# A change to a kernel

A Trainium2 kernel in raw Bass. Each change is traced through the code before it is run; then its result is given, and at the end why.

## The inputs

From the reference program:

~~~python
kernel_name = 'mk_decoder_preln_d1_seqx_r4_457c2c'
~~~

The reference program's inputs, by name, type and shape:

~~~text
x: float32 [4, 512, 512]
itok_BxS_13_99985: int32 [4, 512]
ctx_2048: float32 [4, 512, 512]
L0_attn_w_qkv: float32 [512, 6144]
L0_attn_w_gates: float32 [512, 16]
L0_attn_w_out: float32 [2048, 512]
L0_ffn_gate_w: float32 [8, 512]
L0_ffn_expert_gate: float32 [8, 352, 512]
L0_ffn_expert_up: float32 [8, 352, 512]
L0_ffn_expert_down: float32 [8, 512, 352]
L0_ffn_shared_gate: float32 [704, 512]
L0_ffn_shared_up: float32 [704, 512]
L0_ffn_shared_down: float32 [512, 704]
~~~

## The kernel

This version passes the check below. Parts that the changes do not touch are left out, as marked.

~~~python
from contextlib import ExitStack
import concourse.bass as bass
from concourse import mybir
F32 = mybir.dt.float32
F32R = mybir.dt.float32r
ALU = mybir.AluOpType
ACT = mybir.ActivationFunctionType
P = 128
BATCH, SEQ, D = 4, 512, 512
T = BATCH * SEQ
KC = D // P
TILES = T // P
TB = SEQ // P
HEADS, DH = 16, 128
SOFTCAP = 50.0
SCALE = DH ** -0.5
EPS = 1e-5
PCOLS = sum(SEQ - P * j for j in range(TB))
BLOCK = 32
POFF = {0: 0, 1: SEQ, 3: 2 * SEQ - P, 2: 2 * SEQ}
VOCAB, TOKEN_EXPERTS = 25000, 4
IDS_PER_EXPERT = VOCAB // TOKEN_EXPERTS
PT = TILES // 2
XTILES = TILES + TOKEN_EXPERTS - 1
XBEFORE = (TILES - TB) - (TOKEN_EXPERTS - 1)
XEARLY = TILES - TB + TOKEN_EXPERTS
CLASSES = 3 * TOKEN_EXPERTS
FULL_STEPS = 3
EARLY_FROM, LATE_FROM = 6, 12
LATE = 3
EXPERTS, TOPK, INNER = 8, 2, 352
SHARED = 2 * INNER
ETILES = TOPK * T // P + EXPERTS - 1
ETABLE = ETILES + ETILES % 2
IC = -(-INNER // P)
SC = -(-SHARED // P)
GROUPS = HEADS // TB
U = HEADS * BATCH
CT_COLS = TOKEN_EXPERTS * KC * D
SH_COLS, SH_REST = D, SHARED - D
SH_WIDTH = 2 * D + -(-(2 * SH_REST + EXPERTS) // 64) * 64
SH_UP_COLS, SH_DOWN_COLS = KC * SH_WIDTH, SC * D
UP, DOWN = KC * 2 * INNER, IC * D
EXP_AT = CT_COLS + SH_UP_COLS + SH_DOWN_COLS
PRE_JOBS, PRE_JOB = 34, 1536
PRE_COLS = PRE_JOBS * PRE_JOB
assert PRE_COLS >= EXP_AT + EXPERTS * (UP + DOWN)
def build(nc, x, token_ids, wqk_in, wv_in, wgates, wo_in, pre, out):
    with ExitStack() as ctx:
        I32, U32 = mybir.dt.int32, mybir.dt.uint32
        SBUF0, ALIGN = 16512, 64
        OPERANDS, OPERAND_ALIGN = 192, 256
        class Region:
            def __init__(self, start):
                self.at = start
            def __call__(self, name, shape, dt=F32):
                size = 4
                for n in shape[1:]:
                    size *= n
                if dt == F32R:
                    self.at += (OPERANDS - self.at) % OPERAND_ALIGN
                t = nc.alloc_sbuf_tensor_at(name, shape, dt, offset=self.at)
                self.at += -(-size // ALIGN) * ALIGN
                return t
        def sem(name):
            return ctx.enter_context(nc.semaphore(name))
        bank = [ctx.enter_context(nc.psum_tensor(f"bank{i}", [P, 512], F32)) for i in range(8)]
        sb = Region(SBUF0)
        resid = sb("resid", [P, TILES, D])
        ident = sb("ident", [P, P])
        earlier = sb("earlier", [P, P])
        ones = sb("ones", [P, P])
        neghalf = sb("neghalf", [P, TB])
        iota = sb("iota", [P, P])
        token = sb("token", [P, TOPK, TILES])
        spare = sb("spare", [P, 1])
        stats = sb("stats", [P, TB, 6])
        meanvar = sb("meanvar", [P, TB, 2])
        vareps = sb("vareps", [P, TB])
        rstd = sb("rstd", [P, TB])
        ids = sb("ids", [P, TILES], I32)
        slot_x = sb("slot_x", [P, TILES], U32)
        expert_x = sb("expert_x", [P, XTILES], I32)
        rows_at = sb.at
        rows = sb("rows", [P, TB, D])
        xT_odd = Region(rows_at)("xT_odd", [P, 2, KC, P], F32R)
        first_region = sb.at
        store = sb("store", [P, TOKEN_EXPERTS, 2, KC, D], F32R)
        ct_hi, ct_lo = store[:, :, 0], store[:, :, 1]
        xnT = [(store[:, at, 0], store[:, at, 1]) for at in (0, 2)]
        wv = store[:, 3]
        wv_hi, wv_lo = wv[:, 0], wv[:, 1]
        sb = Region(first_region)
        x3_late = sb("x3_late", [P, PT, D])
        routing_at = sb.at
        weights_at = first_region + 4 * TILES * D
        sb = Region(weights_at)
        expert_w = sb("expert_w", [P, 2, 2 * (UP + DOWN)], F32R)
        second_region = weights_at + 4 * 2 * (UP + DOWN)
        sb = Region(second_region)
        sh_up_hi = sb("sh_up_hi", [P, KC, SH_WIDTH], F32R)
        sh_up_lo = sb("sh_up_lo", [P, KC, SH_WIDTH], F32R)
        sh_down_hi = sb("sh_down_hi", [P, SC, D], F32R)
        sh_down_lo = sb("sh_down_lo", [P, SC, D], F32R)
        raw_at = sb.at
        x3_early = sb("x3_early", [P, PT, D])
        xT_hi = sb("xT_hi", [P, KC, P], F32R)
        xT_lo = sb("xT_lo", [P, KC, P], F32R)
        act_sb = sb("act_sb", [P, SHARED])
        aT_hi = sb("aT_hi", [P, SC, P], F32R)
        aT_lo = sb("aT_lo", [P, SC, P], F32R)
        assert sb.at <= nc.sbuf_usable_end
        early_acts = Region(raw_at)("early_acts", [P, LATE_FROM - 1 - EARLY_FROM, SHARED])
        mid_acts = Region(weights_at)("mid_acts", [P, EARLY_FROM - FULL_STEPS, SHARED])
        sb = Region(second_region + 4 * 2 * (UP + DOWN))
        aT_hi_late = sb("aT_hi_late", [P, SC, P], F32R)
        aT_lo_late = sb("aT_lo_late", [P, SC, P], F32R)
        assert sb.at <= second_region + 4 * 2 * KC * SH_WIDTH
        sb = Region(first_region)
        late_acts = sb("late_acts", [P, LATE, SHARED])
        aT_hi_odd = sb("aT_hi_odd", [P, SC, P], F32R)
        aT_lo_odd = sb("aT_lo_odd", [P, SC, P], F32R)
        assert sb.at <= routing_at
        sb = Region(second_region)
        place_hot = sb("place_hot", [P, TOPK * TILES, P], F32R)
        tile_hot = sb("tile_hot", [P, TOPK * TILES, ETABLE])
        tile_vals = sb("tile_vals", [P, TOPK * TILES, 3 * ETABLE], F32R)
        NE = EXPERTS * TILES
        class Routing:
            def __init__(self, name, at):
                self.region = sb = Region(at)
                self.chosen, self.running, self.ahead, self.places, self.above, self.restart = (
                    sb(f"{name}_{n}", [P, NE]) for n in ("chosen", "running", "ahead", "places", "above", "restart"))
                self.tile_of = sb(f"{name}_tile_of", [P, ETILES, EXPERTS - 1])
                self.tile_f = sb(f"{name}_tile_f", [P, ETILES])
                self.slot_f = sb(f"{name}_slot_f", [P, TILES])
                self.full, self.upto, self.base = (sb(f"{name}_{n}", [P, EXPERTS]) for n in ("full", "upto", "base"))
        by_router = Routing("by_router", routing_at)
        sb = by_router.region
        logits = sb("logits", [P, NE])
        choice = [sb(f"choice{c}", [P, NE]) for c in range(TOPK)]
        best = sb("best", [P, TILES, 8])
        best_at = sb("best_at", [P, TILES, 8], U32)
        best_f = sb("best_f", [P, TILES, TOPK])
        odd_f = sb("odd_f", [P, ETILES])
        share = sb("share", [P, TOPK, TILES])
        share_hi = sb("share_hi", [P, TOPK, TILES], F32R)
        share_lo = sb("share_lo", [P, TOPK, TILES])
        slot_e = sb("slot_e", [P, TOPK, TILES], U32)
        slot_bits = sb("slot_bits", [P, 2, TOPK * TILES], U32)
        slot_at = sb("slot_at", [P, 2, TOPK * TILES])
        ids_f = sb("ids_f", [P, 2, ETILES])
        weights_e = sb("weights_e", [P, ETILES])
        row_max = sb("row_max", [P, TILES])
        row_sum = sb("row_sum", [P, TILES])
        ids_e = sb("ids_e", [P, ETILES], U32)
        expert_e = sb("expert_e", [P, ETILES], I32)
        loads_e = sb("loads_e", [P, ETILES], I32)
        place_e = sb("place_e", [P, ETILES], I32)
        expert_end = sb("expert_end", [P, EXPERTS], I32)
        assert sb.at <= weights_at
        def x3(t):
            return x3_early[:, t, :] if t < PT else x3_late[:, t - PT, :]
        sb = Region(second_region)
        xn = rows
        causal = sb("causal", [P, 2, P])
        gate_den = sb("gate_den", [P, TILES, HEADS])
        denom = sb("denom", [P, TB])
        factor = sb("factor", [P, 2, TB])
        wqk = sb("wqk", [P, 2, 2, KC, DH], F32R)
        wqk_hi, wqk_lo = wqk[:, :, 0], wqk[:, :, 1]
        wo = sb("wo", [P, 2, 2, D], F32R)
        wo_hi, wo_lo = wo[:, :, 0], wo[:, :, 1]
        o_hi = sb("o_hi", [P, 2, SEQ], F32R)
        o_lo = sb("o_lo", [P, 2, SEQ], F32R)
        q_hi, q_lo, k_hi, k_lo = (sb(n, [P, SEQ], F32R) for n in ("q_hi", "q_lo", "k_hi", "k_lo"))
        by_id = Routing("by_id", sb.at)
        ids_ge = by_id.region("ids_ge", [P, TOKEN_EXPERTS + 1, TILES])
        class_len, class_end, class_base = (by_id.region(f"class_{n}", [P, CLASSES]) for n in ("len", "end", "base"))
        whole, past_first, past_second, step_first, step_second = (
            by_id.region(n, [P, TOKEN_EXPERTS]) for n in ("whole", "past_first", "past_second", "step_first", "step_second"))
        class_of = by_id.region("class_of", [P, XTILES, CLASSES - 1])
        xrows = sb("xrows", [P, TB, D])
        assert by_id.region.at <= sb.at
        probs = sb("probs", [P, PCOLS])
        p_hi = sb("p_hi", [P, PCOLS], F32R)
        p_lo = sb("p_lo", [P, PCOLS], F32R)
        assert sb.at <= raw_at
        v_odd = sb("v_odd", [P, 2, TB, D], F32R)
        v_of = [(store[:, 1, 0], store[:, 1, 1]), (v_odd[:, 0], v_odd[:, 1])]
        wg_raw = sb("wg_raw", [P, KC, P])
        wg = sb("wg", [P, KC, P], F32R)
        gateT = wg_raw[:, :, :].rearrange("p k n -> p (k n)")
        pre_at = sb.at
        wv_raw = sb("wv_raw", [P, KC, D])
        wqk_raw = sb("wqk_raw", [P, 2, KC, DH])
        wo_raw = sb("wo_raw", [P, D])
        sb_pre = Region(pre_at)
        pre_raw = sb_pre("pre_raw", [P, PRE_JOB])
        pre_split = sb_pre("pre_split", [P, 2, PRE_JOB], F32R)
        assert sb_pre.at <= nc.sbuf_usable_end
        zeros = sb("zeros", [P, D])
        assert sb.at <= nc.sbuf_usable_end
        wqk_parts = nc.dram_tensor("wqk_parts", (HEADS, 2, P, 2 * KC * DH), F32, kind="Internal").ap()
        wo_parts = nc.dram_tensor("wo_parts", (HEADS, P, 2 * D), F32, kind="Internal").ap()
        wv_parts = nc.dram_tensor("wv_parts", (GROUPS, P, 2 * KC * D), F32, kind="Internal").ap()
        pre_parts = nc.dram_tensor("pre_parts", (P, 2, PRE_COLS), F32, kind="Internal").ap()
        xn_rows = nc.dram_tensor("xn_rows", (T, D), F32, kind="Internal").ap()
        xs = nc.dram_tensor("xs", (XTILES * P, D), F32, kind="Internal").ap()
        xs_out = nc.dram_tensor("xs_out", (XTILES * P, D), F32, kind="Internal").ap()
        x3_rows = nc.dram_tensor("x3_rows", (T + P, D), F32, kind="Internal").ap()
        names = """x_tile0 x_tile1 x_tile2 x_tile3 x_loaded const_ready ln_eps ln_rstd xn_ready xr_ready x3_ready xnT_ready xnT_hi_done xnT_lo_done
        wg_loaded wg_hi_done wg_split gateT_ready gateT_copied gate_ready gate_sum gate_exp wv_first0 wv_first1 wv_first2 wv_first3
        wqk_loaded wv_loaded wo_loaded wqk_hi_done wv_hi_done wo_hi_done wqk_split wv_split wv_split_dve wo_split
        wqk_stored wv_stored wo_stored wq_cached wk_cached wv_cached wo_cached0 wo_cached1
        pre_loaded pre_hi pre_lo pre_stored
        q_ready k_ready vt_ready s_ready pv_ready y_ready
        qk_hi_done v_hi_done o_hi_done tanh_done exp_done
        q_lo_done k_lo_done v_lo_done p_lo_done o_lo_done sums_zeroed keys_summed factor_done y_added masked stored
        ids_loaded zeros_ready zero_filled_x spare_filled step prefix_ready prefix_read prefix_e_read chosen_ready route_x_done route_e_done
        ct_loaded sh_loaded late_loaded0 late_loaded1 late_loaded2 late_stored
        scat0 scat1 scat2 scat3 gath0 gath1 gath2 gath3 gath4 gath5 gath6 gath7 x_added table_ready ids_ready xn_stored0 xn_stored1 xn_turned0 xn_turned1 x3_stored0 x3_stored1 x3_turned0 x3_turned1 e_added sh_zeroed
        logits_read minus_max exp_router
        up_loaded down_loaded
        """ + " ".join(f"{ph}_{n}" for ph in "xse" for n in ("xT_ready", "xT_hi", "xT_lo", "up", "silu", "act", "aT_ready", "aT_hi", "aT_lo", "y", "y_out"))
        names += " " + " ".join(f"{n}{j}" for n in ("x_row", "e_row", "x_y_stored") for j in range(2))
        S = {n: sem(n) for n in names.split()}
        scat = [S[f"scat{i}"] for i in range(TB)]
        gath = [S[f"gath{i}"] for i in range(PT)]
        XT, AT, YB, X_LAST = 4, 5, 7, 6
        XT_DVE = 6
        NSUMS = SEQ // BLOCK * (P // BLOCK) * TB
        sums = bank[6][:, 0:NSUMS].rearrange("p (c a j) -> p c a j", a=P // BLOCK, j=TB)
        totals = bank[6][0:BLOCK, NSUMS:NSUMS + SEQ // BLOCK]
        FIRST_ROUTED = 12
        ZTILES = 4
        NCH = {"x": KC, "s": SC, "e": IC}
        SH_BANKS = ((0, SH_COLS), (SH_COLS, SH_COLS), (2 * SH_COLS, 2 * SH_REST + EXPERTS))
        ACT_PARTS = ((0, SH_COLS), (SH_COLS, SHARED))
        HALVES = {"x": 1, "s": 2, "e": 1}
        WIDTH = {"x": D, "s": INNER, "e": INNER}
        NSTEPS = {"x": XTILES, "s": TILES, "e": ETILES}
        def chunk(ph, c):
            total = HALVES[ph] * WIDTH[ph]
            return c * P, min(P, total - c * P)
        def by_twos(engine, step, start, stop):
            if start % 2:
                step(start // 2, 1)
                start += 1
            with engine.Fori(start // 2, stop // 2) as i:
                step(i, 0)
                step(i, 1)
            if stop % 2:
                step(stop // 2, 0)
        def by_fours(engine, step, start, stop):
            first, end = -(-start // 4), stop // 4
            for g in range(start, 4 * first):
                step(g // 4, g % 4)
            with engine.Fori(first, end) as i:
                for j in range(4):
                    step(i, j)
            for g in range(4 * end, stop):
                step(g // 4, g % 4)
        TURNED_FROM = 4
        TAIL_BANKS = ((0, 1, 2, 3), (1, 2, 3, 1))
        X_FIRST, LAST_AT = 7, 3
        def third_bank(u):
            return 7 if u + 2 <= U - TB else 0
        FIRST_BANKS = (2, 3, 4, 6)
        FIRST_GROUPS = ((0, 2), (2, 3), (3, 4))
        FIRST_V = (0, 1, 5, 7)
        WARM = 24
        LN_LAST = 2 * BATCH + len(FIRST_GROUPS) - 1
        WG_LO = 32
        LN_X, LN_IN = 2, 5
        XN_TURN = LN_IN + 5
        def v_tile(u):
            return u + TB - 1 if 1 <= u <= U - TB else None
        def v_before(u):
            return min(TB + max(u - 1, 0), U)
        SH_PIECES = 2 * (2 * KC + 4)
        E_ROWS, E_AHEAD = 4, 6
        def by_dve(g):
            return g >= E_ROWS and g % 2 == 0
        def xT_bank(ph, g):
            of = XT_DVE if ph == "e" and by_dve(g) else XT
            return bank[of][:, :].rearrange("p (k n) -> p k n", k=KC)
        LAST_PARTS = ((0, SEQ), (SEQ, SEQ), (2 * SEQ, 2 * P))
        PRE_SLOTS = [u for u in range(HEADS + 2, U) if u % TB != 1][:PRE_JOBS]
        CT_JOBS = -(-CT_COLS // PRE_JOB)
        def pre_job(u):
            return PRE_SLOTS.index(u) if u in PRE_SLOTS else None
        def xnT_slot(u):
            b, h = divmod(u, HEADS)
            t = h - XN_TURN
            return TB * (b + 1) + t if b + 1 < BATCH and 0 <= t < TB else None
        def gates_slot(u):
            b, h = divmod(u, HEADS)
            return b + 1 if b + 1 < BATCH and h == XN_TURN + TB else None
# ... lines 300 to 302 left out
        def triple(out_ap, a_hi, a_lo, b_hi, b_lo, first, last):
            nc.tensor.matmul(out_ap, a_hi, b_hi, start=first, stop=False)
            nc.tensor.matmul(out_ap, a_hi, b_lo, start=False, stop=False)
            return nc.tensor.matmul(out_ap, a_lo, b_hi, start=False, stop=last)
        QUADS = P // BLOCK
        def every(row, k):
            return row.rearrange("p (m k) -> p k m", k=KC)[:, k, :]
        def load_turned(tile, source, done):
            for r in range(QUADS):
                nc.sync.dma_start(tile[r * BLOCK:(r + 1) * BLOCK, :].rearrange("x (a q) -> x a q", a=QUADS),
                                  source[:, r * P:(r + 1) * P].rearrange("(a x) q -> x a q", x=BLOCK)).then_inc(done, 16)
        def plain(split):
            return split.bitcast(F32)
        def act_of(t):
            if t < FULL_STEPS or t == TILES - 1:
                return act_sb[:, :]
            if t < EARLY_FROM:
                return mid_acts[:, t - FULL_STEPS, :]
            if t < LATE_FROM - 1:
                return early_acts[:, t - EARLY_FROM, :]
            if t == LATE_FROM - 1:
                return rows[:, 2:4, :].rearrange("p a d -> p (a d)")[:, 0:SHARED]
            return late_acts[:, t - LATE_FROM, :]
        PLACES = [*range(LATE_FROM), TILES - 1, *range(LATE_FROM, TILES - 1)]
        LATE_AT = TILES - LATE
        LATE_BANKS = (3, 0, 1)
        def odd(n):
            return FULL_STEPS <= n < LATE_AT and (n - FULL_STEPS) % 2
        def aT_of(n):
            if n == LATE_AT + 1:
                return aT_hi_late, aT_lo_late
            return (aT_hi_odd, aT_lo_odd) if odd(n) or n >= LATE_AT else (aT_hi, aT_lo)
        def aT_s(n, c0, c1):
            pair = (2, 6) if n >= LATE_AT else (0, 1) if odd(n) else (AT, AT + 1)
            return bank[pair[c0 // KC]][:, c0 % KC * P:(c0 % KC + c1 - c0) * P].rearrange("p (c n) -> p c n", n=P)
        def xT_of(t):
            return (xT_odd[:, 0], xT_odd[:, 1]) if t % 2 else (xT_hi[:, :, :], xT_lo[:, :, :])
        LN_GROUPS = ((0,), (1, 2, 3)) + tuple(tuple(range(TB * b, TB * b + TB)) for b in range(1, BATCH))
        HALF = P // 2
        def y_bank(n):
            if n >= LATE_AT:
                return LATE_BANKS[n - LATE_AT]
            return XT if n >= FULL_STEPS and not odd(n) else YB
        LAST_PARTS_X = ((0, KC // 2), (KC // 2, KC))
        def last_bank(c0, c1):
            return bank[LAST_AT if c0 else AT][:, 0:(c1 - c0) * P].rearrange("p (c n) -> p c n", n=P)
        def aT_parts(ph):
            return {"x": [(0, KC)], "s": [(0, KC), (KC, SC)], "e": [(0, IC - 1), (IC - 1, IC)]}[ph]
        def aT_bank(ph, c0, c1, w):
            return bank[AT + c0 // KC][0:w, c0 % KC * P:(c0 % KC + c1 - c0) * P].rearrange("p (c n) -> p c n", n=P)
        @block.sync
        def _(sp):
            def store_wv(g):
                sp.dma_start(wv_parts[g], plain(wv[:, :, :, :].rearrange("p l k n -> p (l k n)"))).then_inc(S["wv_stored"], 16)
            def store_wqk(h):
                sp.dma_start(wqk_parts[h].rearrange("c p n -> p c n"), plain(wqk[:, :, :, :, :].rearrange("p c l k n -> p c (l k n)"))).then_inc(S["wqk_stored"], 16)
            def store_wo(h):
                sp.dma_start(wo_parts[h], plain(wo[:, h % 2, :, :].rearrange("p l n -> p (l n)"))).then_inc(S["wo_stored"], 16)
            def load_half(c, h, done):
                sp.dma_start(plain(wqk[:, c, :, :, :].rearrange("p l k n -> p (l k n)")), wqk_parts[h, c]).then_inc(S[done], 16)
            def load_wo(w):
                sp.wait_ge(S["y_ready"], TB * (w - 1))
                sp.dma_start(plain(wo[:, w % 2, :, :].rearrange("p l n -> p (l n)")), wo_parts[w % HEADS]).then_inc(S[f"wo_cached{w % 2}"], 16)
            def load_pre(j):
                sp.dma_start(pre_raw[:, :], pre[:, j * PRE_JOB:(j + 1) * PRE_JOB]).then_inc(S["pre_loaded"], 16)
            def load_ct(e):
                sp.dma_start(plain(store[:, e, :, :, :].rearrange("p l k n -> p l (k n)")), pre_parts[:, :, e * KC * D:(e + 1) * KC * D]).then_inc(S["ct_loaded"], 16)
            def load_x(i):
                sp.dma_start(resid[:, i, :], xv[:, i, :]).then_inc(S[f"x_tile{i}"], 16)
            def load_first_v(k):
                sp.dma_start(wv_raw[:, k, :], wv_in[0][:, k, :]).then_inc(S[f"wv_first{k}"], 16)
# ... lines 374 to 393 left out
            def fill(rows_of, done, at, tiles):
                sp.dma_start(rows_of.rearrange("(t p) d -> p t d", p=P)[:, at:at + tiles, :],
                             zeros[:, :].unsqueeze(1).to_broadcast([P, tiles, D])).then_inc(S[done], 16)
            def store_xn(t):
                sp.wait_ge(S["xn_ready"], t + 1)
                sp.dma_start(xn_rows[t * P:(t + 1) * P], xn[:, t % TB, :]).then_inc(S[f"xn_stored{t % TB // 2}"], 16)
            def turn_xn(t):
                sp.wait_ge(S[f"xn_stored{t % TB // 2}"], 32 * (t // TB))
                load_turned(xn[:, t % TB, :], xn_rows[t * P:(t + 1) * P], S[f"xn_turned{t % TB // 2}"])
# ... lines 403 to 470 left out
            def load_row(ph, source, g, j):
                load_turned(rows[:, j, :], source[bass.ds(g * P, P)], S[f"{ph}_row{j}"])
            def load_plain(ph, source, g, j):
                sp.dma_start(rows[:, j, :], source[g * P:(g + 1) * P]).then_inc(S[f"{ph}_row{j}"], 16)
            def store_y(ph, target, g, j):
                sp.wait_ge(S[f"{ph}_y_out"], g + 1)
                sp.dma_start(target[bass.ds(g * P, P)], rows[:, 2 + j, :]).then_inc(S[f"{ph}_y_stored{j}"], 16)
            def step(ph, source, target, i, j, first=False, load=True):
                g = 2 * i + j
                if load:
                    sp.wait_ge(S[f"{ph}_xT_ready"], g + 1)
                    (load_plain if first else load_row)(ph, source, g + 2, j)
                if not first:
                    store_y(ph, target, g - 1, 1 - j)
            def last_steps(ph, source, target):
                n = NSTEPS[ph]
                for g in (n - 2, n - 1):
                    step(ph, source, target, g // 2, g % 2, load=False)
                store_y(ph, target, n - 1, (n - 1) % 2)
# ... lines 490 to 502 left out
            def store_x3(t):
                sp.wait_ge(S["x3_ready"], t + 1)
                sp.dma_start(x3_rows[t * P:(t + 1) * P], x3(t)).then_inc(S[f"x3_stored{t % 2}"], 16)
            def turn_x3(t):
                sp.wait_ge(S[f"x3_stored{t % 2}"], 16 * (t // 2) + 16)
                load_turned(x3(t), x3_rows[t * P:(t + 1) * P], S[f"x3_turned{t % 2}"])
# ... lines 509 to 521 left out
            def store_and_turn(t):
                store_x3(t)
                if t - 1 >= TURNED_FROM:
                    turn_x3(t - 1)
# ... lines 526 to 564 left out
            def rsqrt(n, lo=0, hi=TB):
                pool.wait_ge(S["ln_eps"], n + 1)
                nc.gpsimd.tensor_tensor(rstd[:, lo:hi], vareps[:, lo:hi], neghalf[:, lo:hi], ALU.pow).then_inc(S["ln_rstd"], 1)
            def low(raw, hi, lo, hi_done, n, done):
                pool.wait_ge(S[hi_done], n)
                nc.gpsimd.tensor_tensor(lo, raw, hi.bitcast(F32), ALU.subtract).then_inc(S[done], 1)
            def low_qk(v, c):
                low(wqk_raw[:, c, :, :], wqk_hi[:, c, :, :], wqk_lo[:, c, :, :], "wqk_hi_done", 2 * v + c + 1, "wqk_split")
            def low_v(g, k):
                low(wv_raw[:, k, :], wv_hi[:, k, :], wv_lo[:, k, :], "wv_hi_done", KC * g + k + 1, "wv_split")
            def low_wo(w):
                low(wo_raw[:, :], wo_hi[:, w % 2, :], wo_lo[:, w % 2, :], "wo_hi_done", w + 1, "wo_split")
            def low_pre(j):
                low(pre_raw[:, :], pre_split[:, 0, :], pre_split[:, 1, :], "pre_hi", j + 1, "pre_lo")
# ... lines 579 to 602 left out
            def mask(u):
                pool.wait_ge(S["exp_done"], u + 1)
                for diagonal in (probs[:, 0:2 * SEQ].rearrange("p (a c) -> p a c", a=2)[:, :, 0:P],
                                 probs[:, POFF[3]:POFF[3] + 2 * P].rearrange("p (a c) -> p a c", a=2)):
                    nc.gpsimd.tensor_tensor(diagonal, diagonal, causal[:, :, :], ALU.mult).then_inc(S["masked"], 1)
            def scatter_x(b, i):
                pool.wait_ge(S["xr_ready"], TB * b + i + 1)
                nc.gpsimd.indirect_dma_start(xs, bass.IndirectOffsetOnAxis(slot_x[:, TB * b + i:TB * b + i + 1], 0), xrows[:, i, :], None).then_inc(scat[i], 16)
# ... lines 611 to 655 left out
            def gather_x(t):
                if t >= 2:
                    pool.wait_ge(gath[(t - 2) % PT], 16 * ((t - 2) // PT) + 16)
                tiles = XEARLY if t < PT else XTILES
                nc.gpsimd.indirect_dma_start(x3(t), None, xs_out[0:tiles * P, :], bass.IndirectOffsetOnAxis(slot_x[:, t:t + 1], 0)).then_inc(gath[t % PT], 16)
# ... lines 661 to 679 left out
            def gather(g):
                if g < 2:
                    pool.wait_ge(S["s_xT_ready"], TILES - 1 + g)
                else:
                    pool.wait_ge(S[f"e_row{g % 2}"], 16 * (g // 2))
                if g >= E_ROWS:
                    pool.wait_ge(S["e_xT_ready"], g - E_ROWS + 1)
                nc.gpsimd.indirect_dma_start(rows[:, g % E_ROWS, :], None, x3_rows, bass.IndirectOffsetOnAxis(ids_e[:, g:g + 1], 0)).then_inc(S[f"e_row{g % 2}"], 16)
            def add_rows(g):
                pool.wait_ge(S["e_y_out"], g + 1)
                if g:
                    pool.wait_ge(S["e_added"], 16 * g)
                nc.gpsimd.indirect_dma_start(out, bass.IndirectOffsetOnAxis(ids_e[:, g:g + 1], 0), x3_early[:, g % E_ROWS, :], None, compute_op=ALU.add).then_inc(S["e_added"], 16)
# ... lines 693 to 704 left out
        def _(act):
            def high_v(g, k):
                if g == 0:
                    act.wait_ge(S[f"wv_first{k}"], 16)
                else:
                    act.wait_ge(S["wv_loaded"], 16 * g)
                    act.wait_ge(S["vt_ready"], TB * g)
                    act.wait_ge(S["wv_stored"], 16 * g)
                nc.scalar.activation(wv_hi[:, k, :], wv_raw[:, k, :], ACT.Copy).then_inc(S["wv_hi_done"], 1)
            def high_qk(v, c):
                act.wait_ge(S["wqk_loaded"], 16 * v + 16)
                if v:
                    act.wait_ge(S["k_ready" if c else "q_ready"], v)
                    act.wait_ge(S["wqk_stored"], 16 * v)
                nc.scalar.activation(wqk_hi[:, c, :, :], wqk_raw[:, c, :, :], ACT.Copy).then_inc(S["wqk_hi_done"], 1)
            def high_wo(w):
                act.wait_ge(S["wo_loaded"], 16 * w + 16)
                if w >= 2:
                    act.wait_ge(S["y_ready"], TB * (w - 1))
                    act.wait_ge(S["wo_stored"], 16 * w)
                nc.scalar.activation(wo_hi[:, w % 2, :], wo_raw[:, :], ACT.Copy).then_inc(S["wo_hi_done"], 1)
            def high_pre(j):
                act.wait_ge(S["pre_loaded"], 16 * j + 16)
                if j:
                    act.wait_ge(S["pre_stored"], 16 * j)
                nc.scalar.activation(pre_split[:, 0, :], pre_raw[:, :], ACT.Copy).then_inc(S["pre_hi"], 1)
            def xnT_high(t, of):
                b, i = divmod(t, TB)
                act.wait_ge(S["xnT_ready"], t + 1)
                if b >= 2:
                    act.wait_ge(S["k_ready"], HEADS * (b - 1))
                nc.scalar.activation(xnT[b % 2][0][:, :, i * P:i * P + P], bank[of][:, :].rearrange("p (k n) -> p k n", k=KC), ACT.Copy).then_inc(S["xnT_hi_done"], 1)
            def v_high(n, of):
                g, t = divmod(n, TB)
                act.wait_ge(S["vt_ready"], n + 1)
                if g >= 2:
                    act.wait_ge(S["pv_ready"], TB * (g - 1))
                nc.scalar.activation(v_of[g % 2][0][:, t, :], bank[of][:, :], ACT.Copy).then_inc(S["v_hi_done"], 1)
            def gate_copy(b):
                act.wait_ge(S["gateT_ready"], b + 1)
                if b:
                    act.wait_ge(S["gate_ready"], b)
                nc.scalar.activation(gateT[:, :], bank[3][:, :], ACT.Copy).then_inc(S["gateT_copied"], 1)
            def gate_exp(b):
                act.wait_ge(S["gate_sum"], 2 * b + 2)
                of = gate_den[:, TB * b:TB * b + TB, :]
                nc.scalar.activation(of, of, ACT.Exp, scale=-1.0).then_inc(S["gate_exp"], 1)
            def softmax_part(u):
                if u:
                    act.wait_ge(S["p_lo_done"], u)
                    act.wait_ge(S["keys_summed"], u)
                act.wait_ge(S["s_ready"], u + 1)
                for i, (lo, n) in enumerate(((0, SEQ), (SEQ, SEQ), (2 * SEQ, 2 * P))):
                    nc.scalar.activation(probs[:, lo:lo + n], bank[2 + i][:, 0:n], ACT.Tanh, scale=SCALE / SOFTCAP).then_inc(S["tanh_done"], 1)
                act.wait_ge(S["tanh_done"], 3 * u + 3)
                nc.scalar.activation(probs[:, :], probs[:, :], ACT.Exp, scale=SOFTCAP).then_inc(S["exp_done"], 1)
# ... lines 761 to 769 left out
            def o_part(u):
                act.wait_ge(S["pv_ready"], u + 1)
                if u >= 2:
                    act.wait_ge(S["y_ready"], TB * (u - 1))
                nc.scalar.activation(o_hi[:, u % 2, :], bank[5][:, :], ACT.Copy).then_inc(S["o_hi_done"], 1)
# ... lines 775 to 825 left out
            def xT_high(ph, g):
                act.wait_ge(S[f"{ph}_xT_ready"], g + 1)
                nc.scalar.activation(xT_hi[:, :, :], xT_bank(ph, g), ACT.Copy).then_inc(S[f"{ph}_xT_hi"], 1)
            def y_copy(ph, i, j, wait=True, of=YB):
                act.wait_ge(S[f"{ph}_y"], 2 * i + j + 1)
                if wait:
                    act.wait_ge(S[f"{ph}_y_stored{j}"], 16 * i)
                nc.scalar.activation(rows[:, 2 + j, :], bank[of][:, :], ACT.Copy).then_inc(S[f"{ph}_y_out"], 1)
            def y_copy_e(g):
                act.wait_ge(S["e_y"], g + 1)
                if g >= E_ROWS:
                    act.wait_ge(S["e_added"], 16 * (g - E_ROWS + 1))
                nc.scalar.activation(x3_early[:, g % E_ROWS, :], bank[YB][:, :], ACT.Copy).then_inc(S["e_y_out"], 1)
            def aT_high_last():
                act.wait_ge(S["x_aT_ready"], XTILES)
                for n, (c0, c1) in enumerate(LAST_PARTS_X):
                    if n:
                        act.wait_ge(S["x_y"], XTILES - 1)
                    nc.scalar.activation(aT_hi[:, c0:c1, :], last_bank(c0, c1), ACT.Copy).then_inc(S["x_aT_hi"], 1)
            def aT_high(ph, g):
                act.wait_ge(S[f"{ph}_aT_ready"], g + 1)
                for c0, c1 in aT_parts(ph):
                    w = chunk(ph, c0)[1]
                    nc.scalar.activation(aT_hi[0:w, c0:c1, :], aT_bank(ph, c0, c1, w), ACT.Copy).then_inc(S[f"{ph}_aT_hi"], 1)
            def step(ph, i, j, first=False, last=False, wait=True):
                g = 2 * i + j
                W = WIDTH[ph]
# ... lines 853 to 878 left out
            def xT_high_s(t):
                act.wait_ge(S["s_xT_ready"], t + 1)
                if t >= 2:
                    act.wait_ge(S["s_up"], 2 * t - 2)
                nc.scalar.activation(xT_of(t)[0], bank[XT][:, :].rearrange("p (k n) -> p k n", k=KC), ACT.Copy).then_inc(S["s_xT_hi"], 1)
# ... lines 884 to 916 left out
            def aT_high_s(n):
                act.wait_ge(S["s_aT_ready"], n + 1)
                act.wait_ge(S["s_y"], n if n <= FULL_STEPS or n == LATE_AT else n - 1)
                if n == FULL_STEPS + 1:
                    act.wait_ge(S["s_xT_ready"], TILES)
                for c0, c1 in aT_parts("s"):
                    nc.scalar.activation(aT_of(n)[0][:, c0:c1, :], aT_s(n, c0, c1), ACT.Copy).then_inc(S["s_aT_hi"], 1)
            def exp_logits(n, t0, t1):
                act.wait_ge(S["minus_max"], n)
                part = logits[:, t0 * EXPERTS:t1 * EXPERTS]
                nc.scalar.activation(part, part, ACT.Exp).then_inc(S["exp_router"], 1)
# ... lines 928 to 948 left out
        def _(dve):
            steps = [0]
            def link(instruction):
                steps[0] += 1
                instruction.then_inc(S["step"], 1)
                dve.wait_ge(S["step"], steps[0])
            def ln_stats(n, t):
                link(nc.vector.bn_stats(stats[:, t % TB, :], resid[:, t, :]))
            def ln_eps(n, tiles=range(TB), lo=0, hi=TB):
                for i in tiles:
                    last = nc.vector.bn_aggr(meanvar[:, i, :], stats[:, i, :])
                link(last)
                nc.vector.tensor_scalar(vareps[:, lo:hi], meanvar[:, lo:hi, 1], EPS, None, ALU.add).then_inc(S["ln_eps"], 1)
            def ln_apply(n, t, target, done):
                dve.wait_ge(S["ln_rstd"], n + 1)
                i = t % TB
                nc.vector.tensor_scalar(target, resid[:, t, :], meanvar[:, i, 0:1], rstd[:, i:i + 1],
                                        ALU.subtract, ALU.mult).then_inc(S[done], 1)
            def turn(tile, to=bank[XT]):
                return nc.vector.transpose(to[:, :], tile.rearrange("p (a y k) -> p k a y", a=QUADS, y=BLOCK))
# ... lines 969 to 989 left out
            def route_slots(w, prefix_done, c):
                by = lambda a: a[:, 0:NE].rearrange("p (e t) -> p e t", e=EXPERTS)
                if c == 0:
                    dve.wait_ge(prefix_done, 1)
                    link(nc.vector.tensor_tensor(by(w.places), by(w.ahead), w.base[:, 0:EXPERTS].unsqueeze(2).to_broadcast([P, EXPERTS, TILES]), ALU.add))
                link(nc.vector.tensor_tensor(w.above[:, 0:NE], w.places[:, 0:NE], choice[c][:, 0:NE], ALU.mult))
                link(nc.vector.tensor_reduce(w.slot_f[:, :], w.above[:, 0:NE].rearrange("p (e t) -> p t e", e=EXPERTS), mybir.AxisListType.X, ALU.add))
                link(nc.vector.tensor_copy(slot_e[:, c, :], w.slot_f[:, :]))
            def route_tiles(w, tiles, tile_expert):
                experts = EXPERTS
                owners = w.tile_of[:, 0:tiles, 0:experts - 1]
                link(nc.vector.tensor_tensor(owners, iota[:, 0:tiles].unsqueeze(2).to_broadcast([P, tiles, experts - 1]),
                                             w.upto[:, 0:experts - 1].unsqueeze(1).to_broadcast([P, tiles, experts - 1]), ALU.is_ge))
                link(nc.vector.tensor_reduce(w.tile_f[:, 0:tiles], owners, mybir.AxisListType.X, ALU.add))
                link(nc.vector.tensor_copy(tile_expert[:, :], w.tile_f[:, 0:tiles]))
# ... lines 1005 to 1014 left out
            def per_expert(a):
                return a.unsqueeze(2).to_broadcast([P, TOKEN_EXPERTS, TILES])
# ... lines 1017 to 1076 left out
            def turn_xn(t, to, u):
                dve.wait_ge(S["tanh_done"], 3 * u - 2)
                dve.wait_ge(S[f"xn_turned{t % TB // 2}"], 32 * QUADS * (t // TB))
                turn(xn[:, t % TB, :], bank[to]).then_inc(S["xnT_ready"], 1)
            def xnT_low(t, of):
                b, i = divmod(t, TB)
                dve.wait_ge(S["xnT_hi_done"], t + 1)
                hi, lo = (a[:, :, i * P:i * P + P] for a in xnT[b % 2])
                nc.vector.tensor_tensor(lo, bank[of][:, :].rearrange("p (k n) -> p k n", k=KC), hi.bitcast(F32), ALU.subtract).then_inc(S["xnT_lo_done"], 1)
            def v_low(n, of):
                g, t = divmod(n, TB)
                dve.wait_ge(S["v_hi_done"], n + 1)
                hi, lo = (a[:, t, :] for a in v_of[g % 2])
                nc.vector.tensor_tensor(lo, bank[of][:, :], hi.bitcast(F32), ALU.subtract).then_inc(S["v_lo_done"], 1)
            def lo_part(lo, ps, hi, hi_done, done, n):
                dve.wait_ge(S[hi_done], n)
                nc.vector.tensor_tensor(lo, ps, hi.bitcast(F32), ALU.subtract).then_inc(S[done], 1)
            def y_add(u, i, of=7):
                dve.wait_ge(S["y_ready"], TB * u + i + 1)
                dve.wait_ge(S["factor_done"], u + 1)
                row = resid[:, TB * (u // HEADS) + i, :]
                nc.vector.scalar_tensor_tensor(out=row, in0=bank[of][:, :], scalar=factor[:, u % 2, i:i + 1], in1=row,
                                               op0=ALU.mult, op1=ALU.add).then_inc(S["y_added"], 1)
            def p_part(u):
                if u:
                    dve.wait_ge(S["pv_ready"], u)
                dve.wait_ge(S["masked"], 2 * u + 2)
                link(nc.vector.tensor_copy(p_hi[:, :], probs[:, :]))
                nc.vector.tensor_tensor(p_lo[:, :], probs[:, :], p_hi[:, :].bitcast(F32), ALU.subtract).then_inc(S["p_lo_done"], 1)
# ... lines 1106 to 1116 left out
            def o_low(u):
                lo_part(o_lo[:, u % 2, :], bank[5][:, :], o_hi[:, u % 2, :], "o_hi_done", "o_lo_done", u + 1)
            def sum_keys(u):
                if u == 0:
                    dve.wait_ge(S["sums_zeroed"], 1)
                for j in range(TB):
                    cols = probs[:, POFF[j]:POFF[j] + SEQ - P * j].rearrange("p (c k) -> p c k", k=BLOCK)
                    last = nc.vector.tensor_reduce(sums[:, j * P // BLOCK:, 0, j], cols, mybir.AxisListType.X, ALU.add, apply_transpose=True)
                last.then_inc(S["keys_summed"], 1)
# ... lines 1126 to 1137 left out
            def gate_add(b):
                dve.wait_ge(S["gate_ready"], b + 1)
                of = gate_den[:, TB * b:TB * b + TB, :]
                turned = bank[4][:, :].rearrange("p (t h) -> p t h", t=TB)
                nc.vector.tensor_copy(of, turned[:, :, 0:HEADS]).then_inc(S["gate_sum"], 1)
                dve.wait_ge(S["gate_sum"], 2 * b + 1)
                nc.vector.tensor_tensor(of, turned[:, :, WG_LO:WG_LO + HEADS], of, ALU.add).then_inc(S["gate_sum"], 1)
            def gate_plus(b):
                dve.wait_ge(S["gate_exp"], b + 1)
                of = gate_den[:, TB * b:TB * b + TB, :]
                link(nc.vector.tensor_scalar(of, of, 1.0, None, ALU.add))
            def first_stats(i):
                dve.wait_ge(S[f"x_tile{i}"], 16)
                ln_stats(0, i)
            def first_eps(n):
                lo, hi = FIRST_GROUPS[n]
                ln_eps(n, range(lo, hi), lo, hi)
            def low_v(g, k):
                dve.wait_ge(S["wv_hi_done"], KC * g + k + 1)
                nc.vector.tensor_tensor(wv_lo[:, k, :], wv_raw[:, k, :], wv_hi[:, k, :].bitcast(F32), ALU.subtract).then_inc(S["wv_split_dve"], 1)
# ... lines 1158 to 1241 left out
            def ln_stats_x(first, end):
                dve.wait_ge(S["y_added"], TB * U)
                for i in range(first, end):
                    ln_stats(ln, TB * (BATCH - 1) + i)
            def ln_apply_x():
                for i in range(TB):
                    dve.wait_ge(scat[i], 16 * (BATCH - 1))
                    ln_apply(ln, TB * (BATCH - 1) + i, xrows[:, i, :], "xr_ready")
            def weights_ready(part, g):
                loads = dve.value_load(loads_e[0:1, g:g + 1], min_val=16, max_val=16 * EXPERTS)
                dve.wait_ge(S[part], loads)
            def xT_low(ph, g):
                if ph == "e":
                    weights_ready("up_loaded", g)
                dve.wait_ge(S[f"{ph}_xT_hi"], g + 1)
                nc.vector.tensor_tensor(xT_lo[:, :, :], xT_bank(ph, g), xT_hi[:, :, :].bitcast(F32), ALU.subtract).then_inc(S[f"{ph}_xT_lo"], 1)
            def turn_rows_x(i, j):
                dve.wait_ge(S["x_xT_lo"], 2 * i + j)
                dve.wait_ge(S[f"x_row{j}"], 16 * QUADS * i + (16 if j else 32 - 16 * QUADS))
                turn(rows[:, j, :]).then_inc(S["x_xT_ready"], 1)
            def turn_x3(t):
                dve.wait_ge(S["s_xT_lo"], t)
                dve.wait_ge(S[f"x3_turned{t % 2}"], 16 * QUADS * (t // 2 - TURNED_FROM // 2) + 16 * QUADS)
                turn(x3(t)).then_inc(S["s_xT_ready"], 1)
            def shared_add(n):
                if n >= LATE_AT:
                    dve.wait_ge(S[f"late_loaded{n - LATE_AT}"], 16)
                dve.wait_ge(S["s_y"], n + 1)
                row = resid[:, PLACES[n], :]
                nc.vector.tensor_tensor(row, bank[y_bank(n)][:, :], row, ALU.add).then_inc(S["s_y_out"], 1)
# ... lines 1272 to 1282 left out
            def step(ph, g, j=0, first=False, last=False, between=None):
                W, H = WIDTH[ph], HALVES[ph]
# ... lines 1285 to 1307 left out
            def add_x(t):
                dve.wait_ge(gath[t % PT], 16 * (t // PT) + 16)
                row = resid[:, t, :]
                nc.vector.tensor_tensor(row, row, x3(t), ALU.add).then_inc(S["x_added"], 1)
            def stats_3(t):
                dve.wait_ge(S["x_added"], t + 1)
                ln_stats(0, t)
                for k, group in enumerate(LN_GROUPS):
                    if t == group[-1]:
                        ln_eps(LN_LAST + k, [i % TB for i in group])
            def apply_3(k):
                for t in LN_GROUPS[k]:
                    ln_apply(LN_LAST + k, t, x3(t), "x3_ready")
            def xT_low_s(t):
                dve.wait_ge(S["s_xT_hi"], t + 1)
                hi, lo = xT_of(t)
                nc.vector.tensor_tensor(lo, bank[XT][:, :].rearrange("p (k n) -> p k n", k=KC), hi.bitcast(F32), ALU.subtract).then_inc(S["s_xT_lo"], 1)
# ... lines 1325 to 1329 left out
            def last_y():
                for i in range(1, TB):
                    y_add(U - 1, i, TAIL_BANKS[1][i])
# ... lines 1333 to 1338 left out
            def step_and_turn(i, j):
                step("x", 2 * i + j)
                turn_rows_x(i + 1, j)
# ... lines 1342 to 1347 left out
            def take_x(*tiles):
                for t in tiles:
                    add_x(t)
                    stats_3(t)
# ... lines 1352 to 1357 left out
            def mult_s(g, i):
                dve.wait_ge(S["s_silu"], 2 * g + i + 1)
                if i:
                    nc.vector.tensor_copy(logits[:, g * EXPERTS:(g + 1) * EXPERTS], bank[2][:, 2 * SH_REST:2 * SH_REST + EXPERTS]).then_inc(S["logits_read"], 1)
                lo, hi = ACT_PARTS[i]
                part = act_of(g)[:, lo:hi]
                nc.vector.tensor_tensor(part, part, bank[2][:, SH_REST:2 * SH_REST] if i else bank[1][:, 0:SH_COLS], ALU.mult).then_inc(S["s_act"], 1)
            def aT_low_s(n):
                hi, lo = aT_of(n)
                last = SC - 1
                for c0, c1, read in ((0, KC, 1), (KC, last, 2)):
                    dve.wait_ge(S["s_aT_hi"], 2 * n + read)
                    nc.vector.tensor_tensor(lo[:, c0:c1, :], aT_s(n, c0, c1), hi[:, c0:c1, :].bitcast(F32), ALU.subtract).then_inc(S["s_aT_lo"], 1)
                nc.vector.tensor_tensor(hi[0:HALF, last, :], aT_s(n, last, SC)[HALF:, 0, :], hi[HALF:, last, :].bitcast(F32), ALU.subtract).then_inc(S["s_aT_lo"], 1)
# ... lines 1372 to 1384 left out
            def below_max(t0, t1):
                dve.wait_ge(S["logits_read"], t1)
                part = by_tile(logits, t0, t1)
                link(nc.vector.tensor_reduce(row_max[:, t0:t1], part, mybir.AxisListType.X, ALU.max))
                nc.vector.tensor_tensor(part, part, over(row_max[:, t0:t1], t1 - t0), ALU.subtract).then_inc(S["minus_max"], 1)
# ... lines 1390 to 1412 left out
            def slot_parts():
                bits = slot_e[:, :, :].rearrange("p c t -> p (c t)")
                link(nc.vector.tensor_scalar(slot_bits[:, 0, :], bits, P - 1, None, ALU.bitwise_and))
                link(nc.vector.tensor_scalar(slot_bits[:, 1, :], bits, P.bit_length() - 1, None, ALU.logical_shift_right))
                link(nc.vector.tensor_copy(slot_at[:, :, :], slot_bits[:, :, :]))
            def hot_places(c):
                of = slice(TILES * c, TILES * c + TILES)
                link(nc.vector.tensor_tensor(place_hot[:, of, :], iota[:, :].unsqueeze(1).to_broadcast([P, TILES, P]),
                                             slot_at[:, 0, of].unsqueeze(2).to_broadcast([P, TILES, P]), ALU.is_equal))
            def hot_tiles():
                n = TOPK * TILES
                link(nc.vector.tensor_tensor(tile_hot[:, :, :], iota[:, 0:ETABLE].unsqueeze(1).to_broadcast([P, n, ETABLE]),
                                             slot_at[:, 1, :].unsqueeze(2).to_broadcast([P, n, ETABLE]), ALU.is_equal))
            def hot_values(i, values):
                n = TOPK * TILES
                return nc.vector.tensor_tensor(tile_vals[:, :, i * ETABLE:(i + 1) * ETABLE], tile_hot[:, :, :],
                                               values[:, :, :].rearrange("p c t -> p (c t)").unsqueeze(2).to_broadcast([P, n, ETABLE]), ALU.mult)
            def read_table():
                dve.wait_ge(S["table_ready"], 1)
                table = bank[2]
                link(nc.vector.tensor_scalar(ids_f[:, 0, :], table[:, 0:ETILES], 0.5, spare[:, 0:1], ALU.is_lt, ALU.mult))
                link(nc.vector.scalar_tensor_tensor(out=ids_f[:, 1, :], in0=table[:, 0:ETILES], scalar=-1.0, in1=ids_f[:, 0, :], op0=ALU.add, op1=ALU.add))
                nc.vector.tensor_copy(ids_e[:, :], ids_f[:, 1, :]).then_inc(S["ids_ready"], 1)
                link(nc.vector.tensor_copy(weights_e[:, :], table[:, ETABLE:ETABLE + ETILES]))
                link(nc.vector.tensor_tensor(weights_e[:, :], table[:, 2 * ETABLE:2 * ETABLE + ETILES], weights_e[:, :], ALU.add))
# ... lines 1438 to 1524 left out
            def count_ahead(chosen, to, n):
                pe.wait_ge(S["chosen_ready"], n)
                nc.tensor.matmul(to[:, 0:NE], earlier[:, :], chosen[:, :], start=True, stop=True)
                nc.tensor.matmul(to[:, NE:2 * NE], ones[:, :], chosen[:, :], start=True, stop=True).then_inc(S["prefix_ready"], 1)
            def transpose_xn(t, to):
                pe.wait_ge(S["xn_ready"], t + 1)
                for k in range(KC):
                    last = nc.tensor.transpose(bank[to][:, k * P:k * P + P], every(xn[:, t % TB, :], k), ident[:, :])
                last.then_inc(S["xnT_ready"], 1)
            def gates(b):
                hi, lo = xnT[b % 2]
                for k in range(KC):
                    nc.tensor.matmul(bank[3][:, :], wg[:, k, :], hi[:, k, :], start=(k == 0), stop=False)
                    last = nc.tensor.matmul(bank[3][:, :], wg[:, k, :], lo[:, k, :], start=False, stop=(k == KC - 1))
                last.then_inc(S["gateT_ready"], 1)
            def transpose_gates(b):
                pe.wait_ge(S["gateT_copied"], b + 1)
                for i in range(TB):
                    last = nc.tensor.transpose(bank[4][:, i * P:i * P + P], gateT[:, i * P:i * P + P], ident[:, :])
                last.then_inc(S["gate_ready"], 1)
            def project(c, b, to, ready):
                hi, lo = xnT[b % 2]
                for k in range(KC):
                    last = triple(to[:, :], wqk_hi[:, c, k, :], wqk_lo[:, c, k, :], hi[:, k, :], lo[:, k, :], k == 0, k == KC - 1)
                last.then_inc(S[ready], 1)
            def v_product(n, to, between=None):
                g, t = divmod(n, TB)
                hi, lo = (a[:, :, t * P:t * P + P] for a in xnT[g // GROUPS % 2])
                for k in range(KC):
                    if k == KC // 2 and between:
                        between()
                    last = triple(to[:, :], hi[:, k, :], lo[:, k, :], wv_hi[:, k, :], wv_lo[:, k, :], k == 0, k == KC - 1)
                last.then_inc(S["vt_ready"], 1)
# ... lines 1558 to 1573 left out
            def warm_up():
                for _ in range(WARM):
                    nc.tensor.transpose(bank[FIRST_V[-1]][:, 0:P], ident[:, :], ident[:, :])
# ... lines 1577 to 1614 left out
            def output(u, i, to=7):
                pe.wait_ge(S["o_lo_done"], u + 1)
                weights_ready("wo", u)
                triple(bank[to][:, :], o_hi[:, u % 2, i * P:i * P + P], o_lo[:, u % 2, i * P:i * P + P], wo_hi[:, u % 2, :], wo_lo[:, u % 2, :], True, True).then_inc(S["y_ready"], 1)
            def output_in_turn(u, i):
                if u == 0 and i == 0:
                    pe.wait_ge(S["prefix_read"], 1)
                if TB * u + i:
                    pe.wait_ge(S["y_added"], TB * u + i)
                output(u, i)
# ... lines 1625 to 1698 left out
            def transpose_rows_x(g):
                pe.wait_ge(S[f"x_row{g % 2}"], 16 * (g // 2) + 16)
                for k in range(KC):
                    last = nc.tensor.transpose(bank[XT][:, k * P:k * P + P], every(rows[:, g % 2, :], k), ident[:, :])
                last.then_inc(S["x_xT_ready"], 1)
# ... lines 1704 to 1726 left out
            def act_of_chunk(ph, c):
                c0, w = chunk(ph, c)
                return every(act_sb[:, 0:D], c) if ph == "x" else act_sb[:, c0:c0 + w]
            def transpose_act(ph, g):
                pe.wait_ge(S[f"{ph}_act"], HALVES[ph] * (g + 1))
                for c in range(NCH[ph]):
                    w = chunk(ph, c)[1]
                    last = nc.tensor.transpose(bank[AT + c // KC][0:w, c % KC * P:c % KC * P + P], act_of_chunk(ph, c), ident[:, :])
                last.then_inc(S[f"{ph}_aT_ready"], 1)
            def transpose_act_last():
                pe.wait_ge(S["x_act"], XTILES)
                for c0, c1 in LAST_PARTS_X:
                    for c in range(c0, c1):
                        last = nc.tensor.transpose(last_bank(c0, c1)[:, c - c0, :], act_of_chunk("x", c), ident[:, :])
                last.then_inc(S["x_aT_ready"], 1)
            def transpose_x3(t):
                pe.wait_ge(S["x3_ready"], t + 1)
                for k in range(KC):
                    last = nc.tensor.transpose(bank[XT][:, k * P:k * P + P], every(x3(t), k), ident[:, :])
                last.then_inc(S["s_xT_ready"], 1)
            def matrix(g):
                e = pe.value_load(expert_x[0:1, bass.ds(g, 1)], min_val=0, max_val=TOKEN_EXPERTS - 1)
                return [lambda k, w=P, m=m: m[0:w, bass.ds(e, 1), k, :].rearrange("p a n -> p (a n)") for m in (ct_hi, ct_lo)]
# ... lines 1750 to 1794 left out
            def transpose_act_s(n):
                pe.wait_ge(S["s_act"], 2 * (TILES if n > FULL_STEPS else n + 1))
                if n > LATE_AT:
                    pe.wait_ge(S["s_aT_lo"], 3 * n)
                of = act_of(PLACES[n])
                for c in range(SC - 1):
                    nc.tensor.transpose(aT_s(n, c, c + 1)[:, 0, :], of[:, c * P:c * P + P], ident[:, :])
                nc.tensor.transpose(aT_s(n, SC - 1, SC)[:, 0, :], of[:, SHARED - P:SHARED], ident[:, :]).then_inc(S["s_aT_ready"], 1)
# ... lines 1803 to 1818 left out
            def slot_table():
                pe.wait_ge(S["chosen_ready"], 3)
                n = TOPK * TILES
                for i in range(n):
                    last = nc.tensor.matmul(bank[2][:, 0:3 * ETABLE], place_hot[:, i, :], tile_vals[:, i, :], start=(i == 0), stop=(i == n - 1))
                last.then_inc(S["table_ready"], 1)
            def place(g):
                return pe.value_load(place_e[0:1, bass.ds(g, 1)], min_val=0, max_val=1)
            def e_up(g, p, first=False, between=None):
                products = [[lambda k, at=part + c * INNER: expert_w[:, bass.ds(p, 1), at + 2 * INNER * k:at + 2 * INNER * k + INNER].rearrange("p a n -> p (a n)")
                             for part in (0, UP)] for c in range(2)]
                up("e", g, products, first, between)
            def e_down(g, p, second, between=None):
                down("e", g, *[lambda c, w, at=part: expert_w[0:w, bass.ds(p, 1), at + c * D:at + c * D + D].rearrange("p a n -> p (a n)")
                               for part in (2 * UP, 2 * UP + DOWN)], second, between)
            def transpose_rows_e(i, j):
                pe.wait_ge(S[f"e_row{j % 2}"], 32 * i + 16 * (j // 2) + 16)
                for k in range(KC):
                    last = nc.tensor.transpose(bank[XT][:, k * P:k * P + P], every(rows[:, j % 4, :], k), ident[:, :])
                last.then_inc(S["e_xT_ready"], 1)
# ... lines 1839 to 1850 left out
            def first_rows_e():
                pe.wait_ge(S["s_y_out"], LATE_AT - 1)
                transpose_rows_e(0, 0)
            def first_up_e():
                pe.wait_ge(S["route_e_done"], 1)
                e_up(0, place(0), first=True)
                transpose_rows_e(0, 1)
# ... lines 1858 to 1894 left out
def kernel(x, itok_BxS_13_99985, ctx_2048, L0_attn_w_qkv, L0_attn_w_gates, L0_attn_w_out, L0_ffn_gate_w, L0_ffn_expert_gate, L0_ffn_expert_up, L0_ffn_expert_down, L0_ffn_shared_gate, L0_ffn_shared_up, L0_ffn_shared_down):
# ... lines 1896 to 1924 left out
    args = [nc.dram_tensor(n, a.shape, mybir.dt.from_np(a.dtype), kind="ExternalInput").ap() for n, a in arrays.items()]
    args.append(nc.dram_tensor("out", (T + P, D), F32, kind="ExternalOutput").ap())
# ... lines 1927 to 1930 left out
~~~

## The check

Each version is built for the chip and then run in the instruction-level simulator with its race detector on. The run must end, and the outputs must be finite and agree with the reference within bounds. A version can fail by a data race, a semaphore race, a deadlock, NaN or inf, wrong values, a read of memory that it has not written, or a refusal by the build. The simulator fills memory that was never written with NaN and refuses most reads of bytes that still belong to an earlier tile.

## Change 1, to the kernel above

~~~diff
--- before.py
+++ after.py
@@ -49,7 +49,7 @@
     with ExitStack() as ctx:
         I32, U32 = mybir.dt.int32, mybir.dt.uint32
         SBUF0, ALIGN = 16512, 64
-        OPERANDS, OPERAND_ALIGN = 192, 256
+        OPERANDS, OPERAND_ALIGN = 0, 256
         class Region:
             def __init__(self, start):
                 self.at = start
@@ -81,6 +81,7 @@
         ids = sb("ids", [P, TILES], I32)
         slot_x = sb("slot_x", [P, TILES], U32)
         expert_x = sb("expert_x", [P, XTILES], I32)
+        sb.at += (OPERANDS - sb.at) % OPERAND_ALIGN
         rows_at = sb.at
         rows = sb("rows", [P, TB, D])
         xT_odd = Region(rows_at)("xT_odd", [P, 2, KC, P], F32R)
~~~

### Trace

1. Hunk 1 changes `OPERANDS` from 192 to 0, so every F32R tile placed by `Region` starts at 0 mod 256 rather than 192. Hunk 2 adds `sb.at += (OPERANDS - sb.at) % OPERAND_ALIGN` before `rows_at`, which moves `rows` and all that derives from it. No semaphore, PSUM bank, shape, index or instruction is edited.

2. Where does `rows_at` land? `SBUF0` is 16512. `resid` takes 32768, giving 49280. `ident`, `earlier` and `ones` take 1536 (50816), `neghalf` 64 (50880), `iota` 512 (51392), `token` 128 (51520), `spare` 64 (51584), `stats` 128 (51712). `meanvar`, `vareps`, `rstd`, `ids` and `slot_x` take 64 each (52032), and `expert_x` 76 rounded to 128 (52160). No F32R tile is among these. 52160 is 192 mod 256, so `rows_at` was 52160 and is now 52224, exactly 64 more.

3. Does `xT_odd` still sit on `rows`? `Region(rows_at)` pads by (0 - 52224) % 256 = 0, so it starts at 52224 and covers 4096 bytes, the first two of the four 2048-byte rows. `act_of` for tile 11 and `store_y` use `rows[:, 2:4]`, from 56320 on, the byte where `xT_odd` ends. The overlay is unchanged.

4. Do later tiles keep their relative positions? The old padding at x was (192 - x) % 256; the new one at x + 64 is (0 - x - 64) % 256, which is the same number. F32 tiles only add sizes. So each address after `expert_x` is shifted by 64, provided each region root is also shifted by 64.

5. Roots: `first_region` = 52224 + 8192 = 60416 (was 60352). `routing_at` = 76800 (was 76736). `weights_at` = 60416 + 32768 = 93184, which is 364*256, so `expert_w` starts there unpadded. `second_region` = 93184 + 34816 = 128000 = 500*256. The late region root is 128000 + 34816 = 162816 = 636*256, the byte where `expert_w` ends. All shift by 64, so aliases among `store`, `expert_w`, `late_acts` and the routing tiles keep their pairs.

6. Could a manual overlay lose its fit? `late_acts` runs 60416 to 68864, and the two odd `aT` tiles end at 75008, below `routing_at` 76800. The late pair ends at 168960, below 128000 + 47104 = 175104. The `by_router` chain has an F32R `share_hi`, whose padding is the same by step 4, so its comparison with `weights_at` is between two values each moved by 64. The same holds for `by_id` against `xrows`.

7. Do the tops still fit? From 128000: `sh_up_hi` and `sh_up_lo` 23552 each give 175104; `sh_down_hi` and `sh_down_lo` 12288 each give 199680 = `raw_at`. `x3_early` gives 216064, `xT_hi` and `xT_lo` 220160, `act_sb` 222976, `aT_hi` 226048, `aT_lo` 229120. The Trainium skill's SBUF page gives 224 KiB active per partition, 229376 bytes; its 16 KiB descriptor scratch agrees with a base just above 16384. The margin is 256 bytes, so the assert holds on that figure, although `nc.sbuf_usable_end` itself is not printed.

8. Second chain: `causal`, `gate_den`, `denom` and `factor` reach 130176, then a 128-byte pad puts `wqk` at 130304. `wqk`, `wo`, `o_hi`, `o_lo` and the four q/k tiles reach 163072; `xrows` 171264; `probs` 176384; `p_hi` and `p_lo` 186624, below `raw_at`. `v_odd` 203008, `wg_raw` and `wg` 207104 = `pre_at`. The raw weights reach 221440, `zeros` 223488; `pre_split` ends at 225536. Both are below 229376.

9. Does `zeros` overlapping `pre_split` worsen? It lies at 221440 to 223488 inside 213248 to 225536; both moved by 64, so the bytes shared are the same ones, under the same waits.

10. Is any operand illegal at the new starts? The Trainium skill's SBUF page asks for element alignment, 4 bytes for fp32; multiples of 64 satisfy it, and DMA-transpose alignment does not arise since `load_turned` is a plain copy. Partition starts are untouched, so quadrants do not change.

11. Does any instruction read the new gap 52160 to 52224? No name covers it. Left-out lines, such as `x_step` and `load_expert`, address by tile name where the printed lines show the pattern; they are not guessed at.

12. Forecast: a uniform 64-byte move with orderings intact. The riskiest access is `aT_lo`, ending at 229120, closed by `assert sb.at <= nc.sbuf_usable_end` against 229376. A pass is expected.

Verdict before the run: it passes the check (chance of passing: 95 in 100).

### Result

The version passed the check. It also gave the right result on a Trainium2 chip.

## Why change 1 passed

A near version failed with a data race:

~~~text
RaceCondition: Single-core race (core 0)
WRITE(xT_odd_65) without proper synchronization with prior op READ(rows_64) that updates x_y_stored0 to 160, but this WRITE only waited on x_y_stored0 >= 144. The prior op is SDMA packets on HWDGE queue of SP (qSPDynamicHW) engines 0,1,2,3,4,5,6,7,8,9,10,11,12,13,14,15 (#464 on engine 0).
Prior Instruction I-1016 :  SP DMACopy wait:S[x_y_out]>=19 out=[dt.float32@xs_out_set+1179648:[[512, 128], [1, 512]]] in=[dt.float32@rows_64_set+1024:[[2048, 128], [1, 512]]] queue=qSPDynamicHW mode=Copy oob_is_err=True cce_op=AluOpType.bypass single_packet=False ant_dge_precooked=True  update:S[x_y_stored0]+=16
[cut]
~~~

From that version to this one:

~~~diff
--- before.py
+++ after.py
@@ -82,4 +82,5 @@
         slot_x = sb("slot_x", [P, TILES], U32)
         expert_x = sb("expert_x", [P, XTILES], I32)
+        sb.at += (OPERANDS - sb.at) % OPERAND_ALIGN
         rows_at = sb.at
         rows = sb("rows", [P, TB, D])
~~~

The fragile place is the hand overlay of `xT_odd` on `rows`. With `OPERANDS` at 0, `Region` pads an F32R tile up to a multiple of 256. After `expert_x` the running address is 52160, which is 192 mod 256.

In the near version, `rows` starts there and `rows[:, 2, :]` begins at 56256. `Region(rows_at)` pads `xT_odd` by 64, so it covers 52224 to 56320, and its last 64 bytes lie in row slot 2. `store_y` sends `rows[:, 2 + j, :]` out by DMA. The message's read is `rows_64_set+1024`, element 2 * 512, which is slot 2, waiting on `x_y_out` >= 19, the last of 19 tiles. That store brings `x_y_stored0` to 160, while the write of `xT_odd` waited only for 144. The writer is cut from the message; it is likely `xT_low_s`, since the overlapped bytes are the end of the low half.

In this version `sb.at += (OPERANDS - sb.at) % OPERAND_ALIGN` puts `rows_at` at 52224, the pad is 0, and `xT_odd` ends at 56320, where slot 2 begins. Against the kernel before change 1, every later address moves by 64 together. The rule comes from the code: both tiles must start at the same byte.

The trace in hindsight. The forecast was right. Step 3 decided it: the pad of `xT_odd` is 0 and its end meets slot 2 at 56320. Step 4 carried the rest, showing that every later padding is unchanged when the address moves by 64 and the target residue by 64. The result settles the doubt in step 7 over the unprinted `nc.sbuf_usable_end`: the build accepted 229120. Step 11 rested on left-out lines addressing by tile name, and the passing run agrees with that.

To carry over. When the alignment rule of an address allocator changes, check each tile laid by hand over another: if only one of the two is padded, recompute the end of the padded tile against the slots still read by DMA under the old waits.
